# A change to a kernel

A Trainium2 kernel in raw Bass. Each change is traced through the code before it is run; then its result is given, and at the end why.

## The inputs

The reference program's inputs, by name, type and shape:

~~~text
L0_attn_a_x: float32 [8, 512, 128]
L0_attn_a_Wq: float32 [128, 128]
L0_attn_a_Wk: float32 [128, 128]
L0_attn_a_Wv: float32 [128, 128]
L0_attn_a_Wo: float32 [128, 128]
L0_attn_b_W_attn: float32 [384, 128]
L0_attn_b_W_out: float32 [128, 128]
L0_ffn_Ws: float32 [128, 8]
L0_ffn_bs: float32 [8]
L0_ffn_Wg: float32 [8, 128, 344]
L0_ffn_Wu: float32 [8, 128, 344]
L0_ffn_Wd: float32 [8, 344, 128]
L1_attn_a_Wk: float32 [128, 1024]
L1_attn_a_Wv: float32 [128, 1024]
L1_attn_a_Wq: float32 [128, 1024]
L1_attn_a_Wbeta: float32 [128, 16]
L1_attn_a_Wout: float32 [1024, 128]
L1_attn_b_Wq: float32 [128, 128]
L1_attn_b_Wk: float32 [128, 128]
L1_attn_b_Wv: float32 [128, 128]
L1_attn_b_Wp: float32 [128, 128]
L1_attn_b_bp: float32 [128]
L1_attn_b_rel_embed: float32 [256, 128]
L1_ffn_gate_w: float32 [8, 128]
L1_ffn_down_w: float32 [8, 64, 128]
L1_ffn_down_b: float32 [8, 64]
L1_ffn_up_w: float32 [8, 128, 64]
L1_ffn_up_b: float32 [8, 128]
~~~

## The kernel

This version passes the check below. Parts that the changes do not touch are left out, as marked.

~~~python
from contextlib import ExitStack
import concourse.bass as bass
from concourse import mybir
F32 = mybir.dt.float32
BF16 = mybir.dt.bfloat16
ACT = mybir.ActivationFunctionType
ALU = mybir.AluOpType
AX = mybir.AxisListType
P = 128
T = 512
NT = T // P
H = 16
# ... lines 13 to 67 left out
LAYERS = ["attn_a", "moe_1", "attn_b", "moe_2", "lin_attn", "adapter_1", "rel_attn", "adapter_2"]
CALLS = 2 * len(LAYERS)
def build(nc, a_x, a_wq, a_wk, a_wv, a_wo, b_wattn, b_wout, m_ws, m_bs, m_wg, m_wu, m_wd,
          l_wk, l_wv, l_wq, l_wbeta, l_wout, r_wq, r_wk, r_wv, r_wp, r_bp, r_rel,
          d_gate, d_dw, d_db, d_uw, d_ub, out):
    B = a_x.shape[0]
    F = m_wg.shape[2]
    assert F == 2 * P + 64 + 24
    BN = d_dw.shape[1]
    KD = E * BN // P
    assert (a_x.shape[1], a_x.shape[2]) == (T, P) and r_rel.shape[0] == 2 * P and 2 * BN == P
    with ExitStack() as ctx:
# ... lines 80 to 92 left out
        before = sb("before", [P, E, E])
# ... lines 94 to 119 left out
        xs = [sb(f"x_{n}", [P, NT, P]) for n in "ab"]
# ... lines 121 to 129 left out
        def part(at, shape, dt=F32):
# ... lines 131 to 134 left out
            assert at + words <= WORK, (at + words, WORK)
# ... lines 136 to 165 left out
        assert at <= ring_at + 3072
# ... lines 167 to 212 left out
        const = sem("constants")
        zeroed = sem("zeroed")
        stage_T = sem("stage_transposed")
        set_up = sem("vector_set_up")
        weights = sem("weights_ready")
        started = sem("turn_started")
        entered = sem("turn_entered")
        x_in = [sem(f"x_{n}_loaded") for n in "ab"]
        x_out = sem("x_stored")
        step = sem("vector_step")
        x_done = sem("layer_done")
        normed = sem("norm_stats")
        rstd_ok = sem("norm_rstd")
        xn_ok = sem("norm_rows")
        xn_T = sem("norm_transposed")
        xnT_ok = sem("norm_columns")
# ... lines 229 to 306 left out
        l_sums = sem("lin_states")
        l_o = sem("lin_out_products")
        l_ts = sem("lin_out_scaled")
        l_os = sem("lin_out_rows")
        l_oT = sem("lin_out_transposed")
        l_oTs = sem("lin_out_columns")
        l_y = sem("lin_out_projected")
        d_pool = sem("ad_pooled")
        d_gate_ok = sem("ad_gate_logits")
        d_lgs = sem("ad_logits_ready")
        d_exs = sem("ad_exp")
        d_dn = sem("ad_down_products")
        d_hs = sem("ad_hidden")
        d_ws = sem("ad_mix")
        d_ups = sem("ad_up_scaled")
        d_wTp = sem("ad_mix_transposed")
        d_wTs = sem("ad_mix_column")
        d_y = sem("ad_up_products")
        ended = sem("turn_ended")
# ... lines 326 to 331 stand in the diff
        PAIRS = H // 2
        block = ctx.enter_context(nc.Block())
        loads = [
            (ws[:, :], m_ws), (bs_all[:, :], bass.AP(m_bs.tensor, m_bs.offset, [[0, P], [1, E]])),
            (stage_qk[:, 0, :], a_wq), (stage_qk[:, 1, :], a_wk), (w_a[:, 0, :], a_wv), (w_a[:, 1, :], a_wo),
            (stage[:, 0:3, :], b_wattn.rearrange("(j p) d -> p j d", p=P)),
            (stage[:, 3, :], b_wout), (stage[:, 4, :], r_wq), (stage[:, 5, :], r_wk),
            (stage[:, 6, :], r_wv), (stage[:, 7, :], r_wp),
            (stage[:, 8:10, :], r_rel.rearrange("(j p) d -> p j d", p=P)),
            (stage[:, 10:10 + KD, :], d_dw.rearrange("e c d -> (e c) d").rearrange("(j p) d -> p j d", p=P)),
            (stage[:, 10 + KD:10 + 2 * KD, :].rearrange("p j (e c) -> p (j e) c", e=2),
             d_uw.rearrange("e d c -> d e c")),
            (stage_gate[0:E, :], d_gate),
            (bp_row, r_bp.rearrange("(a n) -> a n", a=1)),
            (up_b[:, :], d_ub), (down_b[:, :], d_db.rearrange("e c -> (e c)").rearrange("(k p) -> p k", p=P)),
        ]
        expert_loads = []
        for w, m in ((wg, m_wg), (wu, m_wu)):
            for h in range(2):
                four = m[4 * h:4 * h + 4].rearrange("e d f -> d e f")
                own = w[:, 11 * h:11 * h + 11, :]
                strips = own[:, 2, :].rearrange("p (e f) -> p e f", e=4)
                expert_loads += [
                    (own[:, 0:2, :].rearrange("p c (r f) -> p (c r) f", r=2), four[:, :, 256:320]),
                    (strips[:, :, 0:24], four[:, :, 320:344]), (strips[:, :, 24:32], four[:, :, 0:8]),
                    (own[:, 3:11, :].rearrange("p (e a) f -> p e (a f)", e=4), four[:, :, 0:256]),
                ]
        for i, parts in enumerate(TILES):
            for e, row, rows, f0 in parts:
                expert_loads.append((wd[row:row + rows, i, :], m_wd[e, f0:f0 + rows, :]))
        lin_loads = [
            (wk_l[:, :], l_wk), (wv_l[:, :], l_wv), (wq_l[:, :], l_wq), (wbeta[:, :], l_wbeta),
            (wout_l[:, :, :], l_wout.rearrange("(c p) d -> p c d", p=P)),
        ]
# ... lines 366 to 391 stand in the diff
            for b in range(B // 2):
                turn(b, b == B // 2 - 1)
        def attn_call(n):
            return n + 2 * (n // 2)
        def moe_call(n):
            return n + 2 + 2 * (n // 2)
        def lin_call(n):
            return n + 8
        def adapter_call(n):
            return n + 10 + 2 * (n // 2)
        def rel_call(n):
            return n + 12
        def column_head(c):
            return (c + 2) % G4
        def pad_bank(i):
            return (3, 7, 4, 5)[i % 4]
        def row_bank(entry):
            what, i = entry
            if (what, i) in (("max", GROUPS - 1), ("heads", GROUPS - 1)):
# ... lines 411 to 418 left out
        def pool_norm(eng, j):
            eng.wait_ge(normed, 12 * norm_number(j) + 12)
            eng.tensor_tensor(rstd[:, :], rstd[:, :], half[:, 0:1].to_broadcast([P, NT]),
                              ALU.pow).then_inc(rstd_ok, 1)
        def pool_attn(eng, p):
            pool_norm(eng, attn_call(2 * p + 1))
            for c in range(JOBS):
# ... lines 426 to 433 left out
                if c == WIDE + 1:
                    pool_norm(eng, moe_call(2 * p))
# ... lines 436 to 473 left out
                    eng.wait_ge(l_vks, NC2 * n + c + 1)
                    v = l_v[:, :, P * c:P * c + P].rearrange("p t (r d) -> p t r d", r=2)
                    eng.tensor_tensor(v, v, l_beta[:, :, 2 * c:2 * c + 2].unsqueeze(3)
                                      .to_broadcast([P, NT, 2, DM]), ALU.mult).then_inc(l_bv, 1)
                if c >= 2:
                    eng.wait_ge(l_ts, NC2 * n + c - 1)
                    eng.wait_ge(l_bv, NC2 * n + c - 1)
                    v = l_v[:, :, P * (c - 2):P * (c - 1)]
                    eng.tensor_tensor(v, v, l_tmp[:, c % 2, :, :], ALU.add).then_inc(l_os, 1)
        @block.gpsimd
        def _(eng):
            zeros = [ident, identb, mask_kq, spread_q, spread_k, mask_row, k_one, val_row] + spaced_q + padded_k
            for z in zeros:
                eng.memset(z[...], 0.0).then_inc(zeroed, 1)
            for o in (keep_ge, head_of, pair_of, before):
                eng.memset(o if o is ones_row else o[...], 1.0).then_inc(zeroed, 1)
            eng.memset(half[:, :], -0.5).then_inc(zeroed, 1)
            eng.wait_ge(zeroed, len(zeros) + 5)
# ... lines 492 to 501 stand in the diff
                              pattern=[[-1, P]], channel_multiplier=1).then_inc(const, 1)
            eng.affine_select(out=before[:, :, :], in_=before[:, :, :], compare_op=ALU.is_gt, fill=0.0, base=0,
                              pattern=[[1, E], [-1, E]], channel_multiplier=0).then_inc(const, 1)
            n_const = 5
            for spread, of_slot in ((spread_q, Q_PART), (spread_k, K_PART)):
                for slot, x_part in enumerate(of_slot):
                    v = spread[:, x_part, :, :, slot, :]
                    eng.affine_select(out=v, in_=v, compare_op=ALU.not_equal, fill=1.0, base=0,
                                      pattern=[[-16, H // 2], [-8, 2], [-1, HD]],
                                      channel_multiplier=1).then_inc(const, 1)
                    n_const += 1
            v = mask_row[:, T - P:T]
            eng.affine_select(out=v, in_=v, compare_op=ALU.is_ge, fill=MASKED, base=0,
                              pattern=[[-1, P]], channel_multiplier=1).then_inc(const, 1)
            n_const += 1
            for hh in range(G4):
                eng.wait_ge(const, n_const)
                eng.affine_select(out=k_one[:, :], in_=k_one[:, :], compare_op=ALU.not_equal, fill=1.0,
                                  base=-(32 * hh + HD), pattern=[[0, 1]],
                                  channel_multiplier=1).then_inc(const, 1)
                n_const += 1
            for tab, n, width in ((head_of, H, HD), (pair_of, 2, DM)):
                eng.affine_select(out=tab[:, :], in_=tab[:, :], compare_op=ALU.is_ge, fill=0.0, base=0,
                                  pattern=[[-width, n]], channel_multiplier=1).then_inc(const, 1)
                n_const += 1
                eng.wait_ge(const, n_const)
                eng.affine_select(out=tab[:, :], in_=tab[:, :], compare_op=ALU.is_gt, fill=0.0, base=width,
# ... lines 529 to 535 stand in the diff
                eng.memset(max_tile[:, :, :, :], 0.0).then_inc(s_zero, 1)
                pool_attn(eng, 0)
                for n in range(2):
                    pool_norm(eng, moe_call(n) + 1)
                pool_attn(eng, 1)
                for n in range(2, 4):
                    pool_norm(eng, moe_call(n) + 1)
                for n in range(2):
                    pool_norm(eng, lin_call(n) + 1)
                    pool_lin(eng, n)
                for n in range(2):
                    pool_norm(eng, adapter_call(n) + 1)
                for n in range(2):
# ... lines 549 to 555 stand in the diff
        def spread_job(w, at):
            return 4 * (at // 2) + 2 * w + at % 2
        def wait_stacked(eng, n, w, at):
            if w == 0:
                eng.wait_ge(a_qst, H // 2 * n + at + 1)
            elif at < 2:
                eng.wait_ge(a_kst, 2 * n + at + 1)
            else:
                eng.wait_ge(a_ksa, (H // 2 - 2) * n + at - 1)
        def spread_bank(i):
            return 4 + i % 4
        def act_norm(eng, j, bk):
            eng.wait_ge(xn_T, norm_number(j) + 1)
            eng.activation(xnTs[j % 2][:, :], bank(bk), ACT.Copy).then_inc(xnT_ok, 1)
        def act_first_parts(eng, n, scale):
            eng.wait_ge(a_proj, 3 * n + 1)
            eng.activation(qk_part(0, 0), bank(0), ACT.Copy, scale=scale).then_inc(a_hi, 1)
            eng.wait_ge(a_proj, 3 * n + 2)
            eng.activation(qk_part(1, 0), bank(1), ACT.Copy).then_inc(a_hi, 1)
# ... lines 575 to 596 left out
        def act_attn(eng, p, scale):
# ... lines 598 to 610 left out
            for c in range(JOBS):
# ... lines 612 to 619 left out
                for what, i in BEHIND.get(c + LEAD, []):
                    if what == "norm":
                        act_norm(eng, attn_call(2 * p + 1), row_bank((what, i)))
# ... lines 623 to 626 left out
                if c == HOOK + 2:
                    act_norm(eng, moe_call(2 * p), 6)
# ... lines 629 to 633 left out
        def act_moe(eng, n):
            for i in range(NTILE):
                if i >= 1 or n % 2 == 1:
                    moe_silu(eng, n, i)
                if i == 9:
                    act_norm(eng, moe_call(n) + 1, 7)
# ... lines 640 to 643 left out
        def act_lin(eng, n):
# ... lines 645 to 651 left out
            for i in range(2 * NC2):
# ... lines 653 to 660 left out
                if i == NC2 + 3:
                    act_norm(eng, lin_call(n) + 1, 7)
# ... lines 663 to 679 left out
                if c >= 2:
                    eng.wait_ge(l_o, NC2 * n + c - 1)
                else:
                    eng.wait_ge(l_zero, n + 1)
                for r in range(2):
                    own = slice(DM * r, DM * r + DM)
                    i = eng.activation(l_st[own, c % 2, :, own],
                                       bank(2 + c % 2)[own, 0:(NT - 1) * P].rearrange("p (u d) -> p u d", d=P)[:, :, own],
                                       ACT.Copy)
                i.then_inc(l_sts, 1)
                if c == 0:
                    value_rows(NT + 2)
                    value_rows(NT + 3)
                if c >= 2:
                    columns(c - 2)
            columns(NC2 - 2)
            columns(NC2 - 1)
        def gate_exp(eng, n):
            g = gates[n // 2]
# ... lines 699 to 705 stand in the diff
                    eng.activation(d_hids[:, m % 2, k, :], bank(k), ACT.Gelu, bias=down_b[:, k:k + 1]).then_inc(d_hs, 1)
            def mix_column(m):
                eng.wait_ge(d_wTp, m + 1)
                eng.activation(gates[m // 2]["wT"][0:E, m % 2, :], bank(6)[0:E, 0:P], ACT.Copy).then_inc(d_wTs, 1)
            hidden_rows(n, (0, 1, 2))
            mix_column(n)
            hidden_rows(n, (3,))
            act_norm(eng, adapter_call(n + 1), 7)
            gate_exp(eng, n + 1)
# ... lines 715 to 721 stand in the diff
            act_parts(eng, n)
            act_stack(eng, n, 0, 0)
            act_stack(eng, n, 0, 1)
            for i in range(P // 8):
                q8 = slice(8 * i, 8 * i + 8)
                eng.wait_ge(r_rel_ok, 2 * (P // 8) * n + 2 * i + 2)
                v = bank((2 * i + 1) % 4).rearrange("p (i t h) -> p h t i", i=8, t=NT)
                eng.activation(sc[:, :, 1:10:4, q8], v[:, :, 1:4, :], ACT.Copy)
                eng.activation(sc[:, :, 3, q8], v[:, :, 3, :], ACT.Copy).then_inc(r_odd, 1)
                eng.wait_ge(r_even, P // 8 * n + i + 1)
                v = bank((2 * i) % 4).rearrange("p (i t h) -> p h t i", i=8, t=NT)
                eng.activation(sc[:, :, 2:7:4, q8], v[:, :, 2:4, :], ACT.Copy).then_inc(r_late, 1)
                if i % 4 == 2 and i // 2 + 1 < H // 2:
                    act_stack(eng, n, 0, i // 2 + 1)
                    act_stack(eng, n, 0, i // 2 + 2)
                if i % 4 == 0 and i > 0:
                    act_stack(eng, n, 1, i // 2)
                    act_stack(eng, n, 1, i // 2 + 1)
            def exps(h):
# ... lines 741 to 749 left out
                                   bank(5 + (3 * h + j) % 2)[:, 0:JOB_N[j]], ACT.Copy).then_inc(r_pTa, 1)
            for i in range(1, PAIRS + 2):
                if i >= 2:
                    exps(2 * i - 3)
                    columns(2 * i - 4)
                if i == PAIRS + 1:
                    act_norm(eng, rel_call(n) + 1, 0)
                if i <= PAIRS:
                    exps(2 * i - 2)
                if i >= 2:
                    columns(2 * i - 3)
                if i >= 4 and i % 2 == 0:
                    group_columns(eng, n, NG * (4 + n) + i // 2 - 2, 7, a_pv, NG * n + i // 2 - 1)
            group_columns(eng, n, NG * (5 + n) - 1, 7, a_pv, NG * (n + 1))
            if n == 0:
                act_first_parts(eng, 1, float(HD) ** -0.5)
            else:
                gate_exp(eng, 2)
            eng.wait_ge(a_oT, 4 + n + 1)
# ... lines 769 to 776 stand in the diff
            for b in range(B // 2):
                act_attn(eng, 0, float(HD) ** -0.5)
                for n in range(2):
                    act_moe(eng, n)
                act_attn(eng, 1, float(P) ** -0.5)
                for n in range(2, 4):
                    act_moe(eng, n)
                for n in range(2):
                    act_lin(eng, n)
# ... lines 786 to 793 stand in the diff
        def fill(eng, bk, count):
            moving = relT[:, :, :].rearrange("p a b -> p (a b)")[:, 0:T]
            for _ in range(count):
                eng.matmul(bank(bk), identb[:, :], moving, start=True, stop=True)
        def pe_norm(eng, j, bk):
            for t in range(NT):
                eng.wait_ge(xn_ok, 4 * norm_number(j) + t + 1)
                m = eng.transpose(bank(bk)[:, P * t:P * t + P], xns[j % 2][:, t, :], ident[:, :])
            m.then_inc(xn_T, 1)
        def pe_project(eng, n, w):
            xnT = xnTs[n % 2]
            eng.wait_ge(xnT_ok, rel_call(n))
            if n == 1:
                eng.wait_ge(r_sum, 6 * PAIRS)
                eng.wait_ge(r_max, 4 * H)
            eng.matmul(bank(0), w[:, 0, :], xnT[:, :], start=True, stop=True).then_inc(a_proj, 1)
            eng.matmul(bank(1), w[:, 1, :], xnT[:, :], start=True, stop=True).then_inc(a_proj, 1)
            for t in range(NT):
                m = eng.matmul(bank(2)[:, P * t:P * t + P], xnT[:, P * t:P * t + P], w[:, 2, :],
# ... lines 813 to 834 left out
        def pe_out(eng, n, call, w_out, bias, bk, meanwhile):
            xn, xnT = xns[n % 2], xnTs[n % 2]
            eng.wait_ge(a_o, NG * (n + 1))
            eng.wait_ge(xnT_ok, call + 1)
# ... lines 839 to 857 left out
        def pe_attn(eng, p, w):
            def wait_place(entry):
# ... lines 860 to 870 left out
                elif what == "norm":
                    eng.wait_ge(xnT_ok, attn_call(2 * p + 1))
# ... lines 873 to 951 left out
            def weigh_group(g, keys):
                last = min(keys[-1], 2)
                eng.wait_ge(s_keep, JOBS * p + ROWS4 * g + G4 * (last + 1))
# ... lines 955 to 985 left out
            def behind(what, i):
                if what == "norm":
                    wait_place((what, i))
                    pe_norm(eng, attn_call(2 * p + 1), row_bank((what, i)))
                elif what == "project":
                    if i == 2 * NG:
                        eng.wait_ge(xnT_ok, attn_call(2 * p + 1))
# ... lines 993 to 1000 left out
            if p > 0:
                eng.wait_ge(xnT_ok, attn_call(2 * p))
# ... lines 1003 to 1009 left out
            for k in range(3 * NG, JOBS + LEAD):
# ... lines 1011 to 1017 left out
                if k >= LEAD:
                    score_columns(k - LEAD)
                    if k - LEAD == HOOK:
                        eng.wait_ge(s_shift, GROUPS * (p + 1))
                        pe_norm(eng, moe_call(2 * p), 6)
# ... lines 1023 to 1052 left out
        def moe_logits(eng, n, bk):
            eng.wait_ge(xnT_ok, moe_call(n))
# ... lines 1055 to 1060 left out
        def pe_moe(eng, n):
            def down(i):
# ... lines 1063 to 1069 left out
                elif i == 11:
                    eng.wait_ge(xnT_ok, moe_call(n) + 1)
# ... lines 1072 to 1084 left out
            for i in range(NTILE):
# ... lines 1086 to 1090 left out
                if i == 9:
                    eng.wait_ge(m_acc, E * n + 1)
                    pe_norm(eng, moe_call(n) + 1, 7)
# ... lines 1094 to 1097 left out
        def pe_lin(eng, n):
            xnT = xnTs[n % 2]
            eng.wait_ge(lin_in, 16 * len(lin_loads))
            eng.wait_ge(xnT_ok, lin_call(n))
# ... lines 1102 to 1125 left out
            for i in range(2 * NC2):
# ... lines 1127 to 1132 left out
                if i == NC2 + 2:
                    pe_norm(eng, lin_call(n) + 1, 7)
# ... lines 1135 to 1138 left out
            def value_products(i):
                if i == NT:
                    eng.wait_ge(l_ssc, n + 1)
                elif i == NT + 1:
                    eng.wait_ge(xnT_ok, lin_call(n) + 1)
# ... lines 1144 to 1150 left out
            if n == 1:
                eng.wait_ge(xnT_ok, lin_call(n) + 1)
# ... lines 1153 to 1205 left out
            def out_rows(c):
# ... lines 1207 to 1214 left out
            for c in range(NC2 + 3):
# ... lines 1216 to 1220 left out
                    if c == 0:
                        eng.wait_ge(l_kr, NC2 * n + NC2)
                        fill(eng, 2, 5)
                    states(c)
                    if c == 0:
                        fill(eng, 3, 3)
                if 1 <= c <= NC2:
                    outputs(c - 1)
                if c >= 3:
                    transposes(c - 3)
                if c >= 4:
                    out_rows(c - 4)
            out_rows(NC2 - 1)
        def gate_products(eng, n, bk):
            eng.wait_ge(d_pool, n + 1)
            eng.matmul(bank(bk)[:, 0:E], gates[n // 2]["rep"], gateT[:, :], start=True, stop=True).then_inc(d_gate_ok, 1)
        def adapter_down(eng, m, k):
            if k == 0:
                eng.wait_ge(xnT_ok, adapter_call(m))
# ... lines 1240 to 1246 stand in the diff
            def down(m):
                for k in range(KD):
                    if k == KD - 1:
                        mix_column(m)
                    adapter_down(eng, m, k)
            def out(m, t):
                return bank(4 + m % 2)[:, P * t:P * t + P]
            def up_bias(m):
                eng.wait_ge(d_wTs, m + 1)
                eng.wait_ge(x_done, 2 * adapter_call(n))
                for t in range(NT):
                    eng.matmul(out(m, t), gates[m // 2]["wT"][0:E, m % 2, :], up_b[:, :], start=(t == 0), stop=False,
                               skip_group_check=True)
            def up(m, tiles):
                if tiles[0] == 0:
                    eng.wait_ge(d_hs, KD * (m + 1))
                    eng.wait_ge(d_ups, m + 1)
                for t in tiles:
                    for k in range(KD):
# ... lines 1266 to 1270 left out
            if n == 0:
                down(n)
            else:
                mix_column(n)
                fill(eng, 7, 4)
            up_bias(n)
            if n == 0:
                pe_norm(eng, adapter_call(n + 1), 7)
                up(n, (0, 1))
            else:
                up(n, (0,))
                pe_norm(eng, adapter_call(n + 1), 7)
                up(n, (1,))
            eng.wait_ge(xnT_ok, adapter_call(n + 1))
            gate_products(eng, n + 1, 7)
            up(n, (2, 3))
            down(n + 1)
            up_bias(n + 1)
            up(n + 1, (0, 1))
# ... lines 1290 to 1296 stand in the diff
                pe_project(eng, n, w)
            fill(eng, 3, 9 if n == 0 else 5)
            eng.wait_ge(a_res, 2 * n + 2)
            eng.wait_ge(a_v, 4 + n + 1)
            pe_spread(eng, n, 0)
            pe_spread(eng, n, 1)
            for i in range(P // 8):
                for par in range(2):
                    k = 2 * i + par
                    if i >= 2:
                        eng.wait_ge((r_even, r_odd)[par], i - 1)
                    if i >= 2 and par == 0:
                        eng.wait_ge(r_late, P // 8 * n + i - 1)
                    c = 8 * i // IC
                    eng.wait_ge(r_qm, 12 * n + c + 1 + c // 2 + 1)
                    if c >= 1:
                        eng.wait_ge(r_qmp, 4 * n + (c + 1) // 2)
                    for q in range(8 * i, 8 * i + 8):
                        first = (P * par - q) % (2 * P)
# ... lines 1316 to 1377 left out
            for i in range(PAIRS + 2):
# ... lines 1379 to 1392 left out
                if i == PAIRS + 1:
                    pe_norm(eng, rel_call(n) + 1, 0)
# ... lines 1395 to 1397 left out
                    qk(i, 2)
                if i >= 4 and i % 2 == 0:
                    weigh(i // 2 - 2)
                if i < 2:
                    fill(eng, 7, (3, 6)[i])
                if i >= 2:
                    columns(2 * i - 3)
            weigh(NG - 1)
            if n == 0:
                pe_project(eng, 1, w)
            else:
                gate_products(eng, 2, 3)
                adapter_down(eng, 2, 0)
            group_rows(eng, n, NG * (5 + n) - 1, 7)
            if n == 1:
                adapter_down(eng, 2, 1)
                adapter_down(eng, 2, 2)
            pe_out(eng, 4 + n, rel_call(n), w[:, 3, :], bp_row, 6,
                   lambda: fill(eng, 3, 2) if n == 0 else adapter_down(eng, 2, 3))
# ... lines 1417 to 1430 stand in the diff
                pe_attn(eng, 0, w_a)
                for n in range(2):
                    pe_moe(eng, n)
                pe_attn(eng, 1, w_b)
                for n in range(2, 4):
                    pe_moe(eng, n)
                for n in range(2):
                    pe_lin(eng, n)
# ... lines 1439 to 1445 stand in the diff
                eng.nop().then_inc(entered, 1)
        @block.vector
        def _(eng):
            steps = [0]
            def link(ins):
                steps[0] += 1
                ins.then_inc(step, 1)
                eng.wait_ge(step, steps[0])
            def flat(n):
                return bank(n).rearrange("p (t d) -> p t d", t=NT)
            def norm_stats(j, loaded_x=None):
                if loaded_x is not None:
                    eng.wait_ge(x_in[j % 2], loaded_x)
                else:
                    eng.wait_ge(x_done, 2 * (j - 1))
                for seen, what, t in ((0, "stats", 0), (0, "stats", 1), (0, "stats", 2), (0, "stats", 3),
                                      (1, "mean", 0), (2, "mean", 1), (3, "mean", 2), (4, "mean", 3),
                                      (5, "var", 0), (6, "var", 1), (7, "var", 2), (8, "var", 3)):
                    if seen:
                        eng.wait_ge(normed, 12 * norm_number(j) + seen)
                    if what == "stats":
                        m = eng.bn_stats(stats[:, t, :], xs[j % 2][:, t, :])
                    elif what == "mean":
                        m = eng.bn_aggr(moments[:, t, :], stats[:, t, :])
                    else:
                        m = eng.tensor_scalar(rstd[:, t:t + 1], moments[:, t, 1:2], EPS, None, ALU.add)
                    m.then_inc(normed, 1)
            def norm_rows(j):
                eng.wait_ge(rstd_ok, norm_number(j) + 1)
                for t in range(NT):
                    eng.tensor_scalar(xns[j % 2][:, t, :], xs[j % 2][:, t, :], moments[:, t, 0:1], rstd[:, t:t + 1],
                                      ALU.subtract, ALU.mult).then_inc(xn_ok, 1)
            def add_to_x(bk, done, n):
                x = xs[n % 2]
# ... lines 1480 to 1524 left out
            def attn(p, loaded_x=None):
# ... lines 1526 to 1550 left out
                for k in range(JOBS + 3):
# ... lines 1552 to 1556 left out
                    if k == 15:
                        norm_stats(attn_call(2 * p + 1), loaded_x)
                    if k == 19:
                        norm_rows(attn_call(2 * p + 1))
# ... lines 1561 to 1564 left out
                    for entry in BEHIND.get(k, []):
# ... lines 1566 to 1568 left out
                        if entry[0] == "out":
                            eng.wait_ge(a_y, 2 * (2 * p + 1))
                            eng.tensor_tensor(xs[0][:, :, :], xs[0][:, :, :],
                                              bank(row_bank(entry)).rearrange("p (t d) -> p t d", t=NT),
                                              ALU.add).then_inc(x_done, 2)
                norm_stats(moe_call(2 * p))
                norm_rows(moe_call(2 * p))
# ... lines 1576 to 1600 left out
            def moe(n):
                x = xs[n % 2]
                def add(e):
# ... lines 1604 to 1613 left out
                    if e == E - 1:
                        eng.wait_ge(m_acc, E * (n + 1))
                        eng.nop().then_inc(x_done, 2)
                for i in range(NTILE):
# ... lines 1618 to 1625 left out
                    if i == 4:
                        norm_stats(moe_call(n) + 1)
                    if i == 7:
                        norm_rows(moe_call(n) + 1)
# ... lines 1630 to 1637 left out
            def lin(n):
# ... lines 1639 to 1641 left out
                norm_stats(lin_call(n) + 1)
                norm_rows(lin_call(n) + 1)
# ... lines 1644 to 1731 left out
                eng.tensor_tensor(xs[n % 2][:, :, :], xs[n % 2][:, :, :],
                                  bank(7).rearrange("p (t d) -> p t d", t=NT), ALU.add).then_inc(x_done, 2)
            def gate_pool(n):
                g = gates[n // 2]
                eng.wait_ge(xnT_ok, adapter_call(n))
# ... lines 1737 to 1749 left out
                link(eng.tensor_tensor(g["eq"], g["eq"], before[:, :, :], ALU.mult))
                link(eng.tensor_tensor(g["gt"], other, mine, ALU.is_gt))
                link(eng.tensor_tensor(g["gt"], g["gt"], g["eq"], ALU.add))
                link(eng.tensor_reduce(g["rank"], g["gt"], AX.X, ALU.add))
            def gate_weights(n):
                g = gates[n // 2]
                w, up = g["w"][:, n % 2, :], g["up"][:, n % 2, :, :]
                eng.wait_ge(d_exs, n + 1)
                link(eng.scalar_tensor_tensor(out=w, in0=g["rank"], scalar=2.0, in1=g["ex"],
                                              op0=ALU.is_lt, op1=ALU.mult))
                link(eng.tensor_reduce(g["s"], w, AX.X, ALU.add))
                link(eng.scalar_tensor_tensor(out=g["s"], in0=g["z"], scalar=1e-8, in1=g["s"],
                                              op0=ALU.mult, op1=ALU.add))
                link(eng.reciprocal(g["s"], g["s"]))
                eng.tensor_scalar(w, w, g["s"][:, 0:1], None, ALU.mult).then_inc(d_ws, 1)
                eng.wait_ge(d_ws, n + 1)
                link(eng.tensor_scalar(g["w4"], w[:, 0:E:2], pair_of[:, 0:1], None, ALU.mult))
                link(eng.scalar_tensor_tensor(out=g["w4"], in0=w[:, 1:E:2], scalar=pair_of[:, 1:2],
                                              in1=g["w4"], op0=ALU.mult, op1=ALU.add))
# ... lines 1769 to 1775 stand in the diff
                                      bank(4 + m % 2).rearrange("p (t d) -> p t d", t=NT), ALU.add).then_inc(x_done, 2)
                norm_stats(adapter_call(n + 1))
                norm_rows(adapter_call(n + 1))
                gate_pool(n + 1)
                gate_logits(n + 1, 7)
# ... lines 1781 to 1788 stand in the diff
                def mask(c):
                    if c == 0:
                        eng.wait_ge(r_shift, n + 1)
                        eng.wait_ge(a_lo, 2 * n + 2)
                    if c >= 2:
                        eng.wait_ge(r_rel_ok, 2 * (P // 8) * n + 2 * (IC // 8) * (c - 1))
                    mask_q(eng, c, 0).then_inc(r_qm, 1)
                    if c % 2 == 0:
                        mask_q(eng, c, 1).then_inc(r_qm, 1)
                mask(0)
                stack_k(n, 0)
                mask(1)
                stack_k(n, 1)
                for i in range(P // 8):
                    eng.wait_ge(r_rel_ok, 2 * (P // 8) * n + 2 * i + 1)
                    v = bank((2 * i) % 4).rearrange("p (i t h) -> p h t i", i=8, t=NT)
                    q8 = slice(8 * i, 8 * i + 8)
                    eng.tensor_copy(sc[:, :, 0:9:4, q8], v[:, :, 0:3, :])
                    eng.tensor_copy(sc[:, :, 7, q8], v[:, :, 3, :]).then_inc(r_even, 1)
# ... lines 1808 to 1835 left out
                for i in range(PAIRS + 2):
# ... lines 1837 to 1839 left out
                        row_max(2 * i - 2, (0, 1, 2, 3))
                    if i >= 5 and i % 2 == 1:
                        heads_out(n, NG * (4 + n) + (i - 5) // 2, 7, r_rden)
                    if i < PAIRS:
                        add(i, 1)
                    if 1 <= i <= PAIRS:
                        row_max(2 * i - 1, (0, 1))
                    if i < PAIRS:
                        add(i, 2)
                    if 1 <= i <= PAIRS:
                        row_max(2 * i - 1, (2, 3))
                    if i == PAIRS:
                        norm_stats(rel_call(n) + 1)
                        norm_rows(rel_call(n) + 1)
                if n == 1:
                    gate_pool(2)
                    gate_logits(2, 3)
                heads_out(n, NG * (5 + n) - 1, 7, r_rden)
                if n == 1:
# ... lines 1859 to 1866 stand in the diff
            b_qk = bank(0)[:, 0:2 * P].rearrange("p (j h d) -> p j h d", j=2, h=H)
            for n, qk in enumerate((stage_qk[:, :, :].rearrange("p j (h d) -> p j h d", h=H), b_qk)):
                eng.tensor_copy(spaced_q[n][:, 0:H * BELOW].rearrange("p (h d) -> p h d", h=H)[:, :, 0:HD],
                                qk[:, 0])
                eng.tensor_copy(padded_k[n][:, :, 0:HD], qk[:, 1])
            eng.tensor_copy(w_b[:, :, :], b4[0][:, 2:4, :]).then_inc(weights, 1)
            eng.tensor_copy(w_r[:, :, :], b4[1]).then_inc(weights, 1)
            eng.tensor_copy(relT[:, 0, 0:2 * P], bank(2)[:, 0:2 * P]).then_inc(set_up, 1)
            eng.tensor_copy(relT[:, 0, 2 * P:3 * P], bank(2)[:, 0:P])
            eng.wait_ge(set_up, 1)
            eng.tensor_tensor(rel_res[:, :], bank(2)[:, 0:2 * P], relT[:, 0, 0:2 * P],
                              ALU.subtract).then_inc(set_up, 1)
            eng.wait_ge(set_up, 2)
            eng.tensor_copy(relT[:, 1, 0:2 * P], rel_res[:, :])
            eng.tensor_copy(relT[:, 1, 2 * P:3 * P], rel_res[:, 0:P])
            eng.tensor_copy(downT[:, 0:2, :], b4[2][:, 2:4, :]).then_inc(weights, 1)
            eng.tensor_copy(downT[:, 2:4, :], b4[3][:, 0:2, :])
            eng.tensor_copy(upT[:, 0:2, :], b4[3][:, 2:4, :]).then_inc(weights, 1)
            eng.tensor_copy(upT[:, 2:4, :], b4[4][:, 0:2, :]).then_inc(weights, 1)
            eng.wait_ge(stage_T, (NSTAGE + 3) // 4 + 1)
            eng.tensor_copy(gateT[:, :], bank(6)[:, 0:E]).then_inc(set_up, 1)
            eng.wait_ge(set_up, 3)
# ... lines 1889 to 1896 stand in the diff
                steps[0] = 0
                attn(0, 16 * b + 16)
                for n in range(2):
                    moe(n)
                attn(1)
                for n in range(2, 4):
                    moe(n)
                for n in range(2):
                    lin(n)
# ... lines 1906 to 1912 stand in the diff
_INS = ['L0_attn_a_x', 'L0_attn_a_Wq', 'L0_attn_a_Wk', 'L0_attn_a_Wv', 'L0_attn_a_Wo', 'L0_attn_b_W_attn',
        'L0_attn_b_W_out', 'L0_ffn_Ws', 'L0_ffn_bs', 'L0_ffn_Wg', 'L0_ffn_Wu', 'L0_ffn_Wd', 'L1_attn_a_Wk',
        'L1_attn_a_Wv', 'L1_attn_a_Wq', 'L1_attn_a_Wbeta', 'L1_attn_a_Wout', 'L1_attn_b_Wq', 'L1_attn_b_Wk',
        'L1_attn_b_Wv', 'L1_attn_b_Wp', 'L1_attn_b_bp', 'L1_attn_b_rel_embed', 'L1_ffn_gate_w',
        'L1_ffn_down_w', 'L1_ffn_down_b', 'L1_ffn_up_w', 'L1_ffn_up_b']
def kernel(**inputs):
    import numpy as _np
    import concourse.bacc as _bacc
    from concourse import mybir as _mybir
    from concourse.bass_utils import run_bass_kernel_spmd as _run
    nc = _bacc.Bacc("TRN2", target_bir_lowering=False, num_devices=1)
    arrays, args = {}, []
    for name in _INS:
        a = _np.ascontiguousarray(inputs[name])
        arrays[f"in_{name}_dram"] = a
        args.append(nc.dram_tensor(f"in_{name}_dram", a.shape, _mybir.dt.from_np(a.dtype), kind="ExternalInput").ap())
    shape = arrays["in_L0_attn_a_x_dram"].shape
    args.append(nc.dram_tensor("out_0_dram", shape, _mybir.dt.float32, kind="ExternalOutput").ap())
    build(nc, *args)
    r = _run(nc, [arrays], core_ids=[0])
    return r.results[0]["out_0_dram"]
~~~

## The check

Each version is built for the chip and then run in the instruction-level simulator with its race detector on. The run must end, and the outputs must be finite and agree with the reference within bounds. A version can fail by a data race, a semaphore race, a deadlock, NaN or inf, wrong values, a read of memory that it has not written, or a refusal by the build. The simulator fills memory that was never written with NaN and refuses most reads of bytes that still belong to an earlier tile. The race detector takes semaphore waits and drains, with what follows from them, as order. Queue order serves between TensorE's matmuls and transposes, except in the row-tile case below; on another engine it does not order a compute instruction's write after an earlier compute instruction's read, whatever the distance. It also counts as data races, when nothing orders them, two engines on one PSUM bank and 32-partition quadrant, reads included; two matmuls from different row tiles of one tiling mode into one bank and quadrant; and two Pool instructions in which different Q7 cores both read or both write the same 16 partitions, the cores being counted from each operand's start partition. A wait on an engine's compute instruction covers its earlier compute instructions. Most reads of SBUF or PSUM bytes last written under another tensor's name are refused, padding included.

## Change 1, to the kernel above

~~~diff
--- before.py
+++ after.py
@@ -326,6 +326,7 @@
         turn_sems = range(step.num, ended.num + 1)
         x_rows = a_x.rearrange("b (t p) d -> b p t d", p=P)
         out_rows = out.rearrange("b (t p) d -> b p t d", p=P)
+        ZEROED = 19
         CONSTS = 5 + 2 * SLOTS + 1 + G4 + 4
         ROW_JOBS = [(3, 2, 0), (2, 3, 0), (0, 4, 2 * P), (1, 4, 0)]
         ROW_AT = {0: 0, 1: P, 2: 3 * P, 3: 6 * P}
@@ -366,26 +367,30 @@
         @block.sync
         def _(sp):
             with nc.allow_non_contiguous_dma(reason="biases by partition"):
+                sp.dma_start(xs[0][:, :, :], x_rows[0]).then_inc(x_in[0], 16)
                 for dst, src in loads:
                     sp.dma_start(dst, src).then_inc(loaded, 16)
-            for m in range(2):
-                sp.dma_start(xs[m][:, :, :], x_rows[m]).then_inc(x_in[m], 16)
+            sp.dma_start(xs[1][:, :, :], x_rows[1]).then_inc(x_in[1], 16)
+            sp.wait_ge(ended, 4)
+            sp.sem_clear(turn_sems)
+            sp.nop().then_inc(started, 1)
             for dst, src in expert_loads:
                 sp.dma_start(dst, src).then_inc(experts_in, 16)
             for dst, src in lin_loads:
                 sp.dma_start(dst, src).then_inc(lin_in, 16)
-            sp.wait_ge(ended, 4)
-            sp.sem_clear(turn_sems)
-            sp.nop().then_inc(started, 1)
             def turn(b, last):
                 sp.wait_ge(x_done, 2 * CALLS - 2)
-                sp.dma_start(xs[0][:, :, :], x_rows[0 if last else 2 * b + 2]).then_inc(x_in[0], 16)
+                if not last:
+                    sp.dma_start(xs[0][:, :, :], x_rows[2 * b + 2]).then_inc(x_in[0], 16)
                 sp.dma_start(out_rows[2 * b], a_out).then_inc(x_out, 16)
                 sp.wait_ge(x_done, 2 * CALLS)
+                if last:
+                    sp.dma_start(out_rows[2 * b + 1], xs[1][:, :, :]).then_inc(x_out, 16)
                 sp.wait_ge(ended, 4)
                 sp.sem_clear(turn_sems)
                 sp.nop().then_inc(started, 1)
-                sp.dma_start(out_rows[2 * b + 1], xs[1][:, :, :]).then_inc(x_out, 16)
+                if not last:
+                    sp.dma_start(out_rows[2 * b + 1], xs[1][:, :, :]).then_inc(x_out, 16)
                 sp.wait_ge(x_out, 32 * b + 32)
                 if not last:
                     sp.dma_start(xs[1][:, :, :], x_rows[2 * b + 3]).then_inc(x_in[1], 16)
@@ -492,10 +497,12 @@
             eng.memset(ones_row, 1.0).then_inc(zeroed, 1)
             eng.wait_ge(zeroed, len(zeros) + 6)
             eng.memset(values[:, :, :, HD:HD + 1], 1.0).then_inc(zeroed, 1)
-            eng.wait_ge(zeroed, len(zeros) + 7)
+            assert len(zeros) + 7 == ZEROED
+            eng.wait_ge(zeroed, ZEROED)
             for m in (ident, identb):
                 eng.affine_select(out=m[:, :], in_=m[:, :], compare_op=ALU.not_equal, fill=1.0, base=0,
                                   pattern=[[-1, P]], channel_multiplier=1).then_inc(const, 1)
+            pool_norm(eng, 0)
             eng.affine_select(out=mask_kq[:, :], in_=mask_kq[:, :], compare_op=ALU.is_ge, fill=MASKED, base=0,
                               pattern=[[1, P]], channel_multiplier=-1).then_inc(const, 1)
             eng.affine_select(out=keep_ge[:, :], in_=keep_ge[:, :], compare_op=ALU.is_ge, fill=0.0, base=0,
@@ -529,7 +536,6 @@
                                   pattern=[[width, n]], channel_multiplier=-1).then_inc(const, 1)
                 n_const += 1
             assert n_const == CONSTS
-            pool_norm(eng, 0)
             eng.nop().then_inc(ended, 1)
             eng.wait_ge(started, 1)
             for b in range(B // 2):
@@ -549,7 +555,8 @@
                     pool_rel(eng, n)
                     pool_norm(eng, rel_call(n) + 1)
                 for n in range(2, 4):
-                    pool_norm(eng, adapter_call(n) + 1)
+                    if n == 2 or b < B // 2 - 1:
+                        pool_norm(eng, adapter_call(n) + 1)
                 eng.nop().then_inc(ended, 1)
                 eng.wait_ge(started, b + 2)
                 eng.nop().then_inc(entered, 1)
@@ -699,7 +706,7 @@
             eng.wait_ge(d_lgs, n + 1)
             eng.activation(g["ex"], g["lg"], ACT.Exp, bias=g["negm"][:, 0:1],
                            accum_out=g["z"][:, 0:1]).then_inc(d_exs, 1)
-        def act_adapters(eng, n):
+        def act_adapters(eng, n, last=False):
             def hidden_rows(m, ks):
                 for k in ks:
                     eng.wait_ge(d_dn, KD * m + k + 1)
@@ -715,7 +722,8 @@
             hidden_rows(n + 1, (0, 1, 2))
             mix_column(n + 1)
             hidden_rows(n + 1, (3,))
-            act_norm(eng, adapter_call(n + 1) + 1, 0)
+            if not last:
+                act_norm(eng, adapter_call(n + 1) + 1, 0)
         def act_rel(eng, n):
             if n == 0:
                 act_first_parts(eng, n, float(HD) ** -0.5)
@@ -769,8 +777,7 @@
             eng.activation(xnTs[n % 2][:, :], bank(6), ACT.Copy).then_inc(a_oTs, 1)
         @block.scalar
         def _(eng):
-            eng.wait_ge(weights, 6)
-            act_norm(eng, 0, 6)
+            act_norm(eng, 0, 5)
             eng.wait_ge(xnT_ok, 1)
             eng.nop().then_inc(ended, 1)
             eng.wait_ge(started, 1)
@@ -786,8 +793,8 @@
                 act_adapters(eng, 0)
                 for n in range(2):
                     act_rel(eng, n)
-                act_adapters(eng, 2)
-                eng.wait_ge(xnT_ok, CALLS)
+                act_adapters(eng, 2, b == B // 2 - 1)
+                eng.wait_ge(xnT_ok, CALLS if b < B // 2 - 1 else CALLS - 1)
                 eng.nop().then_inc(ended, 1)
                 eng.wait_ge(started, b + 2)
                 eng.nop().then_inc(entered, 1)
@@ -1240,7 +1247,7 @@
             if m == 2 and k == 3:
                 eng.wait_ge(d_lgs, m + 1)
             eng.matmul(bank(k), downT[:, k, :], xnTs[m % 2][:, :], start=True, stop=True).then_inc(d_dn, 1)
-        def pe_adapters(eng, n):
+        def pe_adapters(eng, n, last=False):
             def mix_column(m):
                 eng.wait_ge(d_ws, m + 1)
                 eng.transpose(bank(6)[0:E, 0:P], gates[m // 2]["w"][:, m % 2, :], ident[:, :]).then_inc(d_wTp, 1)
@@ -1290,7 +1297,7 @@
             if n == 0:
                 pe_norm(eng, adapter_call(n + 1) + 1, 0)
             up(n + 1, (2, 3))
-            if n > 0:
+            if n > 0 and not last:
                 pe_norm(eng, adapter_call(n + 1) + 1, 0)
         def pe_rel(eng, n, w):
             if n == 0:
@@ -1417,14 +1424,14 @@
         @block.tensor
         def _(eng):
             eng.wait_ge(loaded, 16 * len(loads))
-            eng.wait_ge(const, CONSTS)
+            eng.wait_ge(const, 1)
             for n in range(NSTAGE):
                 m = eng.transpose(bank(n // 4)[:, P * (n % 4):P * (n % 4) + P], stage[:, n, :], ident[:, :])
                 if n % 4 == 3 or n == NSTAGE - 1:
                     m.then_inc(stage_T, 1)
             eng.transpose(bank(6)[:, 0:E], stage_gate[0:E, :], ident[0:E, 0:E]).then_inc(stage_T, 1)
+            pe_norm(eng, 0, 5)
             eng.wait_ge(weights, 6)
-            pe_norm(eng, 0, 6)
             eng.nop().then_inc(ended, 1)
             eng.wait_ge(started, 1)
             for b in range(B // 2):
@@ -1439,7 +1446,7 @@
                 pe_adapters(eng, 0)
                 for n in range(2):
                     pe_rel(eng, n, w_r)
-                pe_adapters(eng, 2)
+                pe_adapters(eng, 2, b == B // 2 - 1)
                 eng.nop().then_inc(ended, 1)
                 fill(eng, 3, 4)
                 eng.wait_ge(started, b + 2)
@@ -1769,7 +1776,7 @@
                 for k in range(KD):
                     i = eng.tensor_scalar(up[:, k, :], upT[:, k, :], g["w4"][:, k:k + 1], None, ALU.mult)
                 i.then_inc(d_ups, 1)
-            def adapters(n, loaded_x=None):
+            def adapters(n, loaded_x=None, last=False):
                 def add(m):
                     eng.wait_ge(d_y, m + 1)
                     eng.tensor_tensor(a_out if m == 2 else xs[m % 2][:, :, :], xs[m % 2][:, :, :],
@@ -1781,8 +1788,9 @@
                 gate_rank(n + 1)
                 gate_weights(n + 1)
                 add(n)
-                norm_stats(adapter_call(n + 1) + 1, loaded_x)
-                norm_rows(adapter_call(n + 1) + 1)
+                if not last:
+                    norm_stats(adapter_call(n + 1) + 1, loaded_x)
+                    norm_rows(adapter_call(n + 1) + 1)
                 add(n + 1)
             def rel(n):
                 parts_of_qk(n, float(HD) ** -0.5)
@@ -1859,8 +1867,10 @@
                     gate_rank(2)
                     gate_weights(2)
                     add_to_x(4, a_y, 5)
+            norm_stats(0, 16)
+            norm_rows(0)
             eng.wait_ge(loaded, 16 * len(loads))
-            eng.wait_ge(const, CONSTS)
+            eng.wait_ge(zeroed, ZEROED)
             for n in range((NSTAGE + 3) // 4):
                 eng.wait_ge(stage_T, n + 1)
             b4 = [bank(n).rearrange("p (j d) -> p j d", d=P) for n in range(8)]
@@ -1889,8 +1899,6 @@
             eng.memset(bank(6), 0.0)
             eng.memset(bank(7), 0.0).then_inc(weights, 1)
             eng.wait_ge(const, CONSTS)
-            norm_stats(0, 16)
-            norm_rows(0)
             eng.nop().then_inc(ended, 1)
             eng.wait_ge(started, 1)
             for b in range(B // 2):
@@ -1906,7 +1914,7 @@
                 adapters(0)
                 for n in range(2):
                     rel(n)
-                adapters(2, 16 * b + 32)
+                adapters(2, 16 * b + 32, b == B // 2 - 1)
                 eng.nop().then_inc(ended, 1)
                 eng.wait_ge(started, b + 2)
                 eng.nop().then_inc(entered, 1)
~~~

### Trace

1. The hunks, in order.
 - `ZEROED = 19` is added.
 - Sync: x[0] loads first, expert and lin loads move after the first `started`, the last turn drops the reload of `xs[0]`, and its second store moves before `ended`.
 - Pool: an assert on 19; `pool_norm(eng, 0)` moves before the `mask_kq` select; the last turn drops norm 16.
 - ACT: `act_norm(eng, 0, 5)` without the `weights` wait; a `last` flag; `xnT_ok` waits for CALLS or CALLS - 1.
 - PE: `const` wait of 1; norm 0 in bank 5 before `weights`; `last` flag.
 - Vector: norm 0 first, then `zeroed` instead of `const`; `last` flag.

2. The constant. `zeros` has 8 names plus `spaced_q` and `padded_k`, which setup enumerates for n = 0, 1, giving 12. Four memsets of 1.0 and `half` make 17 (`len(zeros) + 5`), `ones_row` makes 18, `values` 19. The assert holds and 19 is reachable.

3. Setup progress, checked for a cycle.
 - Vector: `norm_stats(0, 16)` needs only `x_in[0]` at 16 from the first DMA. Its 12 increments reach 12, and `norm_rows(0)` waits `rstd_ok` 1.
 - Pool: it waits only on its own `zeroed` 19, issues ident and identb, then waits `normed` 12 and raises `rstd_ok`. `half` was covered by the `zeroed` wait of 17.
 - PE: it needs `loaded` and `const` 1, transposes the stage, waits `xn_ok` up to 4, raises `xn_T`, then waits `weights` 6, which Vector raises after `stage_T`.
 - ACT: it waits `xn_T`, raises `xnT_ok` and waits it.
 No setup wait depends on `experts_in` or `lin_in` in the printed lines, so moving those DMAs behind `ended` closes no loop.

4. Is `const >= 1` enough for PE? The loop `for m in (ident, identb)` makes ident the first increment. Setup transposes, the gate transpose and `pe_norm` use only `ident`. identb is read by `fill`, which comes after `started`; Vector waits `const` CONSTS before its `ended`, so every constant is ordered before any turn. The first increment can come only from the ident select on the single producing queue.

5. Does Vector still have what CONSTS gave it? Setup copies write `spaced_q`, `padded_k`, `w_b`, `w_r`, `relT`, `downT`, `upT` and `gateT`. Only the first two overlap Pool work, and that work is memsets, covered by `zeroed` 19. The selects afterwards touch other tables. The later `eng.wait_ge(const, CONSTS)` stays in place.

6. Bank 5. KD = 8·64/128 = 4, so NSTAGE = 10 + 8 = 18 and stage transposes fill banks 0 to 4 (17//4 = 4). The gate uses bank 6; Vector memsets 6 and 7. Vector reads 0 to 4 and 6 only. Bank 5 is written by PE in four 128-column transposes, 512 fp32, and read by ACT after `xn_T`. The Trainium skill's PSUM page makes a collision per bank and quadrant between engines; here ACT on 5 can overlap PE or Vector only on other banks. Bank 6 is now left as zeros instead of transposes, which is initialised data. Its memset follows the gateT copy through `set_up` 3. `weights` still counts w_b, w_r, downT, two upT and the memset: 6.

7. Could norm 0 overwrite something live, since it now overlaps the stage loads? It writes `stats`, `moments`, `rstd`, `xns[0]` and `xnTs[0]`. `xs` comes from `sb`. The allocation of xns, xnTs and the norm scratch is in left-out lines, so an overlap with the stage cannot be seen; nothing printed shows one, and these buffers serve every layer.

8. First clear. Besides `ended` itself, which Sync waits to 4, the turn semaphores raised in setup are `normed` (Pool waited 12), `rstd_ok` (Vector waited), `xn_ok` (PE waited 4), `xn_T` (ACT waited) and `xnT_ok` (ACT waited 1). All happen before the four `ended` nops. `weights`, `zeroed`, `const`, `x_in` and `x_out` are declared before `step`, outside the cleared range. `moments` reads of norm 0 precede `xn_ok`, PE's wait, and `started`, so norm 1's writes are ordered.

9. Moved DMAs. The expert and lin loads target weight buffers kept through all turns; their readers wait, for instance `lin_in, 16 * len(lin_loads)`. Later issue delays those readers without removing a wait. The expert wait itself is in left-out lines. The x[1] load remains before `started`; `attn(0, 16*b+16)` waits for it.

10. Last turn counts. `adapter_call(3)` = 10 + 3 + 2 = 15, so the skipped norm is 16. Pool skips n = 3, keeping n = 2, which gives norm 15. ACT skips its final `act_norm`, PE its final `pe_norm`, Vector its stats and rows. All four use b == B//2 - 1. Norms 1 to 15 give `xnT_ok` 15 = CALLS - 1, matching ACT's wait. `adapters(0)` leaves `last` False everywhere.

11. Last clear: is any increment left unordered now that norm 16 no longer forms the chain PE to ACT to `ended`? PE's final increments are `d_y`; Vector's `add(3)` waits `d_y` 4 and raises `x_done` to 32, which Sync waits. ACT's last `d_hs` 16 is waited by PE in `up(3, ...)` before `d_y`, and `d_wTs` by `up_bias`. Pool's last `rstd_ok` is waited in `norm_rows(15)`. So Sync's `x_done` wait covers them, and each engine's waits precede its nop. The `fill(eng, 3, 4)` after PE's `ended` writes bank 3, whose Gelu read was covered by that `d_hs` wait.

12. Outputs. `a_out` is written by `add(2)`, after which `x_done` is 30, and the first store follows. `xs[1]` is written by `add(3)`, `x_done` 32, and the second store follows that wait. Nothing rewrites `xs[1]` in the last turn. `x_out` gains 32 per turn, so `32 * b + 32` is met by both stores. The dropped reload has no reader: the wait of `x_in[0]` for 16b + 32 was inside the skipped `norm_stats`.

13. Weighing. No fault follows from the printed lines. The riskiest new access is norm 0's transposes into bank 5 beside Vector's setup reads; it closes because 18 stage blocks end in bank 4 and ACT waits `xn_T`. The clear of the last turn closes by `sp.wait_ge(x_done, 2 * CALLS)`. What remains is unseen allocation of the norm buffers. The forecast is a pass.

Verdict before the run: it passes the check (chance of passing: 87 in 100).

### Result

The version passed the check.

## Why change 1 passed

A near version deadlocked:

~~~text
DeadlockException: Deadlock detected!
simulate(): machine quiescent with 5 timeline(s) still parked — deadlock:
  Core 0: ACT is stuck at I-9759 (EventSemaphore, just after kernel.py:713): norm_columns (Sem119) is 15 and must be >= 16. Everything found on this core that adds to it has run; ACT I-9745 (Activation, kernel.py:576) is the last in program order.
  Core 0: PE is stuck at I-38287 (EventSemaphore, just after kernel.py:804): turn_started (Sem108) is 4 and must be >= 5. SP I-164 (ISA, kernel.py:390) would add 1, but SP is stuck at it.
[cut]
~~~

From that version to this one:

~~~diff
--- before.py
+++ after.py
@@ -795,5 +795,5 @@
                     act_rel(eng, n)
                 act_adapters(eng, 2, b == B // 2 - 1)
-                eng.wait_ge(xnT_ok, CALLS)
+                eng.wait_ge(xnT_ok, CALLS if b < B // 2 - 1 else CALLS - 1)
                 eng.nop().then_inc(ended, 1)
                 eng.wait_ge(started, b + 2)
~~~

The easiest place to break is the last turn, where norm 16 is dropped on four engines while ACT still has to count the norms before it reports. `act_adapters` skips `act_norm(eng, adapter_call(n + 1) + 1, 0)` when `last` is set. `adapter_call(3)` is 3 + 10 + 2 = 15, so that turn raises `xnT_ok` to 15 only, and `CALLS` is 16. The line that keeps it right is `eng.wait_ge(xnT_ok, CALLS if b < B // 2 - 1 else CALLS - 1)`.

The near version has `eng.wait_ge(xnT_ok, CALLS)` there, and its message shows the rest: ACT parks because `norm_columns` is 15 and must be at least 16, with everything that adds to it already run. PE waits for `turn_started` 5, which is `b + 2` at b = 3, the last turn. From the code, ACT then never issues its `ended` nop, so `ended` stays short of 4 at Sync's `sp.wait_ge(ended, 4)` and `started` stays at 4. SP I-164 is the instruction the message says would add the missing 1.

The deciding rule comes from the code and the message: a wait must not ask for more increments than are issued on that path. Pool, PE and Vector skip norm 16 under the same last-turn condition, so no other consumer of it is left.

The trace in hindsight. The forecast was right. Step 10 decided it: norms 1 to 15, `xnT_ok` 15, matched to `CALLS - 1`. Step 13 calls bank 5 the riskiest access; the near run shows the count of step 10 breaking, but step 10 had closed it. Step 7 rested on left-out allocation, step 9 on the left-out expert wait, steps 8 and 10 on the unprinted `norm_number`, and step 11's `d_y` on left-out lines. The pass settles these for the simulator only; a chip was not run.

To carry over. When a change drops a step from the last trip of a loop, recount every semaphore that the step raised and check each end-of-trip wait, on every engine, against the count of that trip.
